# A change to a kernel

A Trainium2 kernel in raw Bass. Each change is traced through the code before it is run; then its result is given, and at the end why.

## The inputs

The reference program's inputs, by name, type and shape:

~~~text
x: float32 [1250, 1024]
src: int32 [40000]
dst: int32 [40000]
edge_type_8: int32 [40000]
L0_gnn_weight: float32 [8, 1024, 1024]
L0_gnn_root: float32 [1024, 1024]
L0_gnn_bias: float32 [1024]
L0_gnn_w_gate: float32 [2048, 1024]
L0_gnn_b_gate: float32 [1024]
L0_ffn_Wr: float32 [8, 1024]
L0_ffn_br: float32 [8]
L0_ffn_W1: float32 [8, 512, 1024]
L0_ffn_b1: float32 [8, 512]
L0_ffn_W2: float32 [8, 1024, 512]
L0_ffn_b2: float32 [8, 1024]
L0_ffn_gamma: float32 [1024]
L0_ffn_beta: float32 [1024]
~~~

## The kernel

This version passes the check below. Parts that the changes do not touch are left out, as marked.

~~~python
import itertools
from contextlib import ExitStack
import concourse.bass as bass
import concourse.mybir as mybir
from concourse.bass import IndirectOffsetOnAxis
F32 = mybir.dt.float32
F32R = mybir.dt.float32r
F16 = mybir.dt.float16
I32 = mybir.dt.int32
ALU = mybir.AluOpType
ACT = mybir.ActivationFunctionType
AX = mybir.AxisListType
P = 128
N, D, R, E, F = 1250, 1024, 8, 8, 512
HALF = 512
TILES = -(-N // P)
KD = D // P
KF = F // P
# ... lines 19 to 26 left out
BLOCKS = LONG_GROUPS * LONG + TILES * GROUP + TILES * SHORT
QUADS = 2 * LONG_GROUPS + SIDE_GROUPS
BLOCK_T = P
BLOCKS_T = (2 * N + E * (BLOCK_T - 1)) // BLOCK_T
TILES_T = BLOCKS_T
# ... lines 32 to 38 stand in the diff
CW = KD * HALF
PIECE = 1024
PIECES = CW // PIECE
EPS = 1e-5
Y_PAD = 1 << 20
# ... lines 44 to 50 left out
IN_FLIGHT = 8
# ... lines 52 to 57 stand in the diff
    ctx = ExitStack()
    with ctx:
        def sb(name, shape, dt=F32):
            return ctx.enter_context(nc.sbuf_tensor(name, shape, dt))
        def sem(name):
            return ctx.enter_context(nc.semaphore(name))
        y_dram = nc.dram_tensor("y_rows", (R * N, D), F32, kind="Internal").ap()
        zx_dram = nc.dram_tensor("zx_rows", (N, D), F32, kind="Internal").ap()
# ... lines 66 to 71 stand in the diff
        acc = sb("acc", [P, TILES, D])
# ... lines 73 to 81 left out
        stats = sb("stats", [P, 2, 2, 6])
# ... lines 83 to 101 left out
        psum = ctx.enter_context(nc.psum_tensor("psum", [P, 8, HALF], F32))
        bank = [psum[:, i, :] for i in range(8)]
# ... lines 104 to 106 left out
        landed = [sem(f"landed{i}") for i in range(SLOTS)]
        PLACED = [16 * len(range(i, EC, IN_FLIGHT)) for i in range(IN_FLIGHT)]
# ... lines 109 to 116 left out
            def link(ins):
                v_links[0] += 1
                ins.then_inc(v_chain, 1)
                v.wait_ge(v_chain, v_links[0])
            return link
        def transpose(pe, to, of, n=P):
            return pe.transpose(to, of, ident[:n, :n])
# ... lines 124 to 181 left out
            def ssem(name):
                return stage.enter_context(nc.semaphore(name))
# ... lines 184 to 324 left out
        index = acc[:, :, :].rearrange("p t d -> p (t d)")
# ... lines 326 to 335 left out
        two_f, part_f = carve(2 * BUCKETS), carve(1)
# ... lines 337 to 354 left out
        lane_i, lane_f, part_i = carve(P, I32), carve(P), carve(1, I32)
# ... lines 356 to 358 left out
        count_i, count_hi = carve(BUCKETS, I32), carve(BUCKETS, I32)
        spread = work[:, 2048:2048 + 2 * LOOK * P // 2].bitcast(F16).rearrange("p (s n) -> p s n", s=2)
# ... lines 361 to 370 stand in the diff
        X_PIECES = HALVES_E * PIECES
# ... lines 372 to 374 left out
        LO_PIECE, STORED_PIECE = ({(c + (m + d) // TILES, (m + d) % TILES): p for (c, m), p in EXPERT_PIECE.items()}
# ... lines 376 to 378 left out
        with ExitStack() as stage:
            def ssem(name):
                return stage.enter_context(nc.semaphore(name))
# ... lines 382 to 407 left out
            def _(sp):
# ... lines 409 to 434 left out
                def chunk(r, c, s):
                    for m in range(TILES):
# ... lines 437 to 455 left out
                        if m in (2, 4, 6, 8):
# ... lines 457 to 466 stand in the diff
                                for i in range(2):
                                    sp.wait_ge(x_stored[i], 16 * X_PIECES)
                            for t in {2: (0, 1, 2)}.get(m, (m,) if m > 2 else ()):
                                sp.dma_start(acc[:, t, :], bias[0:1, :].to_broadcast([P, D])).then_inc(bias_in, 16)
                chunk(0, 1, 1)
                for r in range(1, R):
# ... lines 473 to 479 stand in the diff
            def _(act):
# ... lines 481 to 836 left out
            def ssem(name):
                return stage.enter_context(nc.semaphore(name))
            def ssb(name, shape, dt=F32):
                return stage.enter_context(nc.sbuf_tensor(name, shape, dt))
# ... lines 841 to 999 left out
        with ExitStack() as stage:
            def ssem(name):
                return stage.enter_context(nc.semaphore(name))
            def ssb(name, shape, dt=F32):
                return stage.enter_context(nc.sbuf_tensor(name, shape, dt))
            x_s = ssb("x_s", [P, 2, D])
# ... lines 1006 to 1019 left out
            def load_rows(sp, m):
                at = slice(m * P, m * P + rows(m))
                sp.dma_start(x_s[:rows(m), m % 2, :], x[at, :]).then_inc(x_in[m % 2], 16)
                sp.dma_start(z_s[:rows(m), m % 2, :], zx_dram[at, :]).then_inc(zx_in[m % 2], 16)
# ... lines 1024 to 1031 stand in the diff
                    raw_free(sp, PIECES * (CH_GATEU + 1) + q)
# ... lines 1033 to 1035 left out
                sp.dma_start(br_bc[:, :], br[0:1, :].to_broadcast([P, E])).then_inc(wr_in, 16)
                sp.dma_start(b1_sb[:, :, :], b1).then_inc(wr_in, 16)
                load_rows(sp, 1)
                for m in range(2, TILES):
                    store_rows(sp, m - 2)
                    sp.wait_ge(x1_stored[m % 2], 16 * (m // 2))
                    load_rows(sp, m)
                store_rows(sp, TILES - 2)
# ... lines 1044 to 1050 stand in the diff
                    act.wait_ge(done, m + 1)
# ... lines 1052 to 1195 left out
        COLS = 2 * TILES
        routing = ctx.enter_context(ExitStack())
        def route_sb(name, shape, dt=F32):
            return routing.enter_context(nc.sbuf_tensor(name, shape, dt))
        weight_of = route_sb("weight_of", [P, 2, TILES])
        token_at, row_at = route_sb("token_at", [P, TILES_T], I32), route_sb("row_at", [P, TILES_T], I32)
# ... lines 1202 to 1208 stand in the diff
        t_in = [sem(f"e_t{i}") for i in range(TOKEN_SLOTS)]
        def token_slot(b):
            return t_s[:, b % TOKEN_SLOTS, :] if b % TOKEN_SLOTS < 2 else w_raw[:, 0, :]
        def gather_tokens(pool, b):
            pool.indirect_dma_start(token_slot(b), None, t_dram, IndirectOffsetOnAxis(ap=token_at[:, b:b + 1], axis=0),
                                    bounds_check=N - 1, oob_is_err=False).then_inc(t_in[b % TOKEN_SLOTS], 16)
        ringing = ctx.enter_context(ExitStack())
        ring = ringing.enter_context(nc.sbuf_tensor("ring", [P, 2, 2, 2, CW], F32R))
# ... lines 1217 to 1220 left out
        with ExitStack() as stage:
            def ssem(name):
                return stage.enter_context(nc.semaphore(name))
            def ssb(name, shape, dt=F32):
                return stage.enter_context(nc.sbuf_tensor(name, shape, dt))
# ... lines 1226 to 1229 left out
            over, same = ssb("over", [P, TILES, E, E]), ssb("same", [P, TILES, E, E])
            rank, chosen = ssb("rank", [P, TILES, E]), ssb("chosen", [P, COLS, E])
# ... lines 1232 to 1237 left out
            place, place_i = ssb("place", [P, COLS]), ssb("place_i", [P, COLS], I32)
            low_i, high_i = ssb("low_i", [P, COLS], I32), ssb("high_i", [P, COLS], I32)
            low_f, high_f = ssb("low_f", [P, COLS]), ssb("high_f", [P, COLS])
            later = ring[:, 1, :, :, :].rearrange("p a b n -> p (a b n)")
            hot_low = later[:, 0:COLS * P].rearrange("p (c n) -> p c n", c=COLS)
# ... lines 1243 to 1249 stand in the diff
            past = ssb("past", [P, BLOCKS_T, E - 1])
            used, last, turn = ssb("used", [P, E]), ssb("last", [P, E]), ssb("turn", [P, E])
            match, by_end, turn_i = ssb("match", [P, E, E]), ssb("by_end", [P, E, E]), ssb("turn_i", [P, BLOCKS_T], I32)
            made, exp_in, exp_out = ssem("r_made"), ssem("r_expin"), ssem("r_expout")
# ... lines 1254 to 1257 left out
            def _(pool):
                pool.memset(r_tri[:, :], 1.0).then_inc(made, 1)
                pool.memset(r_ones[:, :], 1.0).then_inc(made, 1)
# ... lines 1261 to 1271 stand in the diff
            @block.sync
# ... lines 1273 to 1278 left out
                act.activation(ex[:, :], low[:, :], ACT.Exp).then_inc(exp_out, 1)
# ... lines 1280 to 1286 stand in the diff
                pe.wait_ge(hot_ready, 1)
                for c in range(COLS):
# ... lines 1289 to 1299 left out
            def _(v):
# ... lines 1301 to 1303 left out
                link(v.tensor_tensor(lg, lg, br_bc[:, :].unsqueeze(1).to_broadcast([P, TILES, E]), ALU.add))
                v.reduce_max(top[:, :], lg, axis=AX.X)
# ... lines 1306 to 1312 stand in the diff
                link(v.tensor_copy(lane_f[:, :], lane_i[:, :]))
                link(v.tensor_scalar(before[:, :, :], before[:, :, :], 0.0, None, ALU.is_lt))
# ... lines 1315 to 1344 left out
                link(v.tensor_tensor(start[:, :], block_end[:, :], blocks_f[:, :], ALU.subtract))
                link(v.tensor_tensor(past[:, :, :], lane_f[:, 0:BLOCKS_T].unsqueeze(2).to_broadcast([P, BLOCKS_T, E - 1]),
# ... lines 1347 to 1352 stand in the diff
                link(v.tensor_tensor(prefix[:, :, :], prefix[:, :, :], chosen[:, :, :], ALU.mult))
                link(v.reduce_sum(place[:, :], prefix[:, :, :], axis=AX.X))
# ... lines 1355 to 1405 left out
                v.tensor_scalar(par_of[:, :], turn_i[:, :], 1, None, ALU.bitwise_and)
                v.reduce_sum(turn[:, :], match[:, :, :], axis=AX.X)
# ... lines 1408 to 1427 stand in the diff
                return stage.enter_context(nc.semaphore(name))
            def ssb(name, shape, dt=F32):
                return stage.enter_context(nc.sbuf_tensor(name, shape, dt))
            tT_hi, tT_lo = ssb("tT_hi", [P, KD, P], F32R), ssb("tT_lo", [P, KD, P], F32R)
            h_raw, hT_s = w_raw[:, 1, 0:F], w_raw[:, 1, F:2 * F].rearrange("p (f n) -> p f n", f=KF)
# ... lines 1433 to 1439 stand in the diff
            s1_done, o_first, s2_done, o_read, o_added = (
# ... lines 1441 to 1463 stand in the diff
                for at in B2_AT:
                    sp.dma_start(o_s[at:at + E, 0, :], b2).then_inc(b2_in, 16)
                for n in range(HALVES_E):
                    if n == 2:
                        for i in range(2):
# ... lines 1469 to 1474 stand in the diff
                        if n % 2 == 0:
                            end = sp.value_load(end_of[0:1, k - 2:k - 1], min_val=1, max_val=BLOCKS_T + 1)
                            row = sp.value_load(row_of[0:1, k:k + 1], min_val=0, max_val=(HALVES_E - 2) * P)
                        sp.wait_ge(done, end)
# ... lines 1479 to 1527 stand in the diff
                    act.wait_ge(t_free, b + 1)
                    if b >= 1:
# ... lines 1530 to 1544 stand in the diff
                    if b >= 1:
                        act.wait_ge(h_lo, b)
                    for f in range(KF):
                        i = act.activation(hT_s[:, f, :], bank[5][:, f * P:(f + 1) * P], ACT.Relu,
# ... lines 1549 to 1587 stand in the diff
                    for q in range(2):
                        v.wait_ge(t_hi, 2 * b + q + 1)
                        v.tensor_tensor(tT_lo[:, 4 * q:4 * q + 4, :], four(2 + q, P),
                                        tT_hi[:, 4 * q:4 * q + 4, :].bitcast(F32), ALU.subtract).then_inc(t_lo, 1)
                def hidden_rows(b):
                    v.wait_ge(s1_done, b + 2)
                    if b >= 1:
                        v.wait_ge(th_done, b)
# ... lines 1596 to 1649 stand in the diff
                    pe.wait_ge(t_in[b % TOKEN_SLOTS], 16 * (b // TOKEN_SLOTS + 1))
# ... lines 1651 to 1655 left out
                def first(b, par, need):
# ... lines 1657 to 1659 left out
                    pe.wait_ge(w1_ready, need)
                    n = 0
                    for x_, k2 in ((tT_hi, 0), (tT_hi, 1), (tT_lo, 0)):
                        for k in range(KD):
                            w_ = ring[:, bass.ds(par, 1), 0, k2, k * F:(k + 1) * F].rearrange("p o n -> p (o n)")
# ... lines 1665 to 1684 stand in the diff
                        pe.wait_ge(relu_done, b)
# ... lines 1686 to 1704 stand in the diff
                now = None
                for b in range(BLOCKS_T):
                    before = now
                    now = (pe.value_load(par_of[0:1, b:b + 1], min_val=0, max_val=1),
                           pe.value_load(need_of[0:1, b:b + 1], min_val=1, max_val=E))
# ... lines 1710 to 1723 stand in the diff
# ... lines 1724 to 1763 left out
~~~

## The check

Each version is built for the chip and then run in the instruction-level simulator with its race detector on. The run must end, and the outputs must be finite and agree with the reference within bounds. A version can fail by a data race, a semaphore race, a deadlock, NaN or inf, wrong values, a read of memory that it has not written, or a refusal by the build. The simulator fills memory that was never written with NaN and refuses most reads of bytes that still belong to an earlier tile. The race detector takes semaphore waits and drains, with what follows from them, as order. Queue order serves between TensorE's matmuls and transposes, except in the row-tile case below; on another engine it does not order a compute instruction's write after an earlier compute instruction's read, whatever the distance. It also counts as data races, when nothing orders them, two engines on one PSUM bank and 32-partition quadrant, reads included; two matmuls from different row tiles of one tiling mode into one bank and quadrant; and two Pool instructions in which different Q7 cores both read or both write the same 16 partitions, the cores being counted from each operand's start partition. A wait on an engine's compute instruction covers its earlier compute instructions. Most reads of SBUF or PSUM bytes last written under another tensor's name are refused, padding included.

## Change 1, to the kernel above

~~~diff
--- before.py
+++ after.py
@@ -32,7 +32,7 @@
 LISTS = TILES_T + TILES_T % 2
 HALVES_E = 2 * E
 RING = 4
-B2_AT = (0, 32, 64)
+B2_AT = (0, 32)
 B2_K = 72
 BUCKETS = TILES * R
 CHUNKS_R, CH_ROOT, CH_GATEX, CH_GATEU, CH_EXP = 2 * R, 2 * R, 2 * R + 2, 2 * R + 4, 2 * R + 6
@@ -52,6 +52,9 @@
 SLOTS = 8
 PASSES = QUADS // 2
 UNITS = 4 * TILES
+FIRST_LATE = BLOCKS_T - 8
+PAIRS = TILES // 2
+RSQRT_SEED = float(0x5F3759DF)
 def rows(m):
     return min(P, N - m * P)
 def program(nc, x, src, dst, etype, wchunks, bias, b_gate, wr, br, b1, b2, gamma, beta, out):
@@ -66,6 +69,7 @@
         t_dram = nc.dram_tensor("t_rows", (N, D), F32, kind="Internal").ap()
         sum_dram = nc.dram_tensor("sum_rows", ((TILES + 1) * P, D), F32, kind="Internal").ap()
         sorted_dram = nc.dram_tensor("sorted_rows", (BLOCKS * P, 3), F32, kind="Internal").ap()
+        x1_dram = nc.dram_tensor("x1_rows", (N, D), F32, kind="Internal").ap()
         we_dram = nc.dram_tensor("split_experts", (HALVES_E * P, 2 * CW), F32, kind="Internal").ap()
         local_dram = nc.dram_tensor("local_rows", (3 * P, P), F16, kind="Internal").ap()
         w_raw = sb("w_raw", [P, 2, PIECE])
@@ -361,10 +365,7 @@
         l_rec = work[:, 2048:2048 + 3 * BLOCKS].rearrange("p (j w) -> p j w", w=3)
         zeros = work[:, 7 * HALF:8 * HALF]
         ZERO_CHUNK = 2
-        def zero_steps(c, m):
-            if c not in (ZERO_CHUNK, ZERO_CHUNK + 1):
-                return ()
-            return ((m, c - ZERO_CHUNK),) + (((TILES, c - ZERO_CHUNK),) if m == TILES - 1 else ())
+        SPARE_ROWS = ((N, P), (N + P, (TILES + 1) * P - N - P))
         used[0] = first_reused
         x_raw = carve(2 * PIECE).rearrange("p (s n) -> p s n", s=2)
         x_hi, x_lo = (carve(2 * PIECE, F32R).rearrange("p (s n) -> p s n", s=2) for _ in range(2))
@@ -457,10 +458,11 @@
                             q = m // 2 + 1
                             raw_free(sp, 4 * (c + 1) + q)
                             load_piece(sp, c + 1 + q // 4, q % 4)
-                        for t, h in zero_steps(c, m):
-                            if (t, h) == (0, 0):
-                                sp.wait_ge(zero_made, 1)
-                            sp.dma_start(sum_dram[t * P:(t + 1) * P, h * HALF:(h + 1) * HALF], zeros).then_inc(zeroed, 16)
+                        if (c, m) == (ZERO_CHUNK, 0):
+                            sp.wait_ge(zero_made, 1)
+                            for at, n in SPARE_ROWS:
+                                for h in range(2):
+                                    sp.dma_start(sum_dram[at:at + n, h * HALF:(h + 1) * HALF], zeros[:n, :]).then_inc(zeroed, 16)
                         if c == RELATION_CHUNKS - 1:
                             if m == 2:
                                 sp.wait_ge(sorted_in, 16)
@@ -473,7 +475,7 @@
                     for s in range(2):
                         chunk(r, 2 * r + s, s)
                 sp.wait_ge(bias_in, 16 * TILES)
-                sp.wait_ge(zeroed, 32 * (TILES + 1))
+                sp.wait_ge(zeroed, 32 * len(SPARE_ROWS))
                 for i in range(4):
                     sp.wait_ge(y_stored[i], 16 * 5 * R)
             @block.scalar
@@ -1024,8 +1026,9 @@
             def store_rows(sp, m):
                 sp.wait_ge(t_ready, m + 1)
                 at = slice(m * P, m * P + rows(m))
-                sp.dma_start(out[at, :], x_s[:rows(m), m % 2, :]).then_inc(x1_stored[m % 2], 16)
+                sp.dma_start(x1_dram[at, :], x_s[:rows(m), m % 2, :]).then_inc(x1_stored[m % 2], 16)
                 sp.dma_start(t_dram[at, :], acc[:rows(m), m, :]).then_inc(t_stored, 16)
+                sp.dma_start(sum_dram[at, :], acc[:rows(m), m, :]).then_inc(t_stored, 16)
             @block.sync
             def _(sp):
                 for q in range(2, PIECES):
@@ -1044,7 +1047,7 @@
                 store_rows(sp, TILES - 1)
                 for i in range(2):
                     sp.wait_ge(x1_stored[i], 16 * (TILES // 2))
-                sp.wait_ge(t_stored, 16 * TILES)
+                sp.wait_ge(t_stored, 32 * TILES)
             @block.scalar
             def _(act):
                 def hi(m, done, out_sem, b):
@@ -1202,7 +1205,8 @@
         expert_of = route_sb("expert_of", [P, BLOCKS_T], I32)
         par_of, need_of = route_sb("par_of", [P, BLOCKS_T], I32), route_sb("need_of", [P, BLOCKS_T], I32)
         end_of, row_of = route_sb("end_of", [P, E], I32), route_sb("row_of", [P, E], I32)
-        route_w = route_sb("route_w", [P, TILES, B2_K])
+        bias_at = route_sb("bias_at", [P, BLOCKS_T], F32R)
+        bulk_at = route_sb("bulk_at", [P, TILES], I32)
         slot_w = route_sb("slot_w", [P, TILES_T])
         t_s = route_sb("t_s", [P, 2, D])
         TOKEN_SLOTS = 3
@@ -1243,7 +1247,8 @@
             hot_token = later[:, CW:CW + COLS * LISTS].rearrange("p (c n) -> p c n", c=COLS)
             hot_weight = later[:, 2 * CW:2 * CW + 2 * COLS * LISTS].rearrange("p (c h n) -> p c h n", c=COLS, h=2)
             hot_high = ssb("hot_high", [P, COLS, LISTS])
-            rounded = ssb("rounded", [P, TILES, E], F32R)
+            part_i, part_f = ssb("part_i", [P, 1], I32), ssb("part_f", [P, 1])
+            later_k, bulk_f = ssb("later_k", [P, TILES]), ssb("bulk_f", [P, TILES])
             part_w = ssb("part_w", [P, 2, COLS], F32R)
             listed, empty, tokens = ssb("listed", [P, TILES_T]), ssb("empty", [P, TILES_T]), ssb("tokens", [P, TILES_T])
             spare_row = ssb("spare_row", [P, 1])
@@ -1261,11 +1266,12 @@
                 pool.iota(lane_i[:, :], pattern=[[1, P]], base=0, channel_multiplier=0).then_inc(made, 1)
                 pool.iota(before_i[:, :, :], pattern=[[-1, E], [1, E]], base=0, channel_multiplier=0).then_inc(made, 1)
                 pool.iota(token_i[:, :], pattern=[[P, TILES]], base=1, channel_multiplier=1).then_inc(made, 1)
-                pool.wait_ge(made, 5)
+                pool.iota(part_i[:, :], pattern=[[0, 1]], base=0, channel_multiplier=1).then_inc(made, 1)
+                pool.wait_ge(made, 6)
                 pool.affine_select(out=r_tri[:, :], in_=r_tri[:, :], compare_op=ALU.is_gt, fill=0.0, base=0,
                                    pattern=[[1, P]], channel_multiplier=-1).then_inc(made, 1)
                 pool.memset(t_s[:, :, :], 0.0).then_inc(made, 1)
-                pool.wait_ge(made, 7)
+                pool.wait_ge(made, 8)
                 pool.wait_ge(token_ready, 1)
                 for b in range(TOKEN_SLOTS):
                     gather_tokens(pool, b)
@@ -1280,7 +1286,7 @@
             @block.tensor
             def _(pe):
                 flat = chosen[:, :, :].rearrange("p c e -> p (c e)")
-                pe.wait_ge(made, 6)
+                pe.wait_ge(made, 7)
                 pe.wait_ge(chosen_ready, 2)
                 pe.matmul(bank[0][:, 0:COLS * E], r_tri[:, :], flat, start=True, stop=True)
                 pe.matmul(bank[1][:, 0:COLS * E], r_ones[:, :], flat, start=True, stop=True).then_inc(counted, 1)
@@ -1306,7 +1312,9 @@
                 mine, other = lg.unsqueeze(3).to_broadcast(four_d), lg.unsqueeze(2).to_broadcast(four_d)
                 v.tensor_tensor(over[:, :, :, :], other, mine, ALU.is_gt)
                 v.tensor_tensor(same[:, :, :, :], other, mine, ALU.is_equal)
-                v.wait_ge(made, 6)
+                v.wait_ge(made, 7)
+                link(v.tensor_scalar(part_i[:, :], part_i[:, :], 31, None, ALU.bitwise_and))
+                v.tensor_copy(part_f[:, :], part_i[:, :])
                 v.tensor_copy(before[:, :, :], before_i[:, :, :])
                 v.tensor_copy(token_f[:, :], token_i[:, :])
                 v.memset(ones_c[:, :], 1.0)
@@ -1347,6 +1355,7 @@
                                      start[:, 1:E].unsqueeze(1).to_broadcast([P, BLOCKS_T, E - 1]), ALU.is_ge))
                 link(v.reduce_sum(listed[:, 0:BLOCKS_T], past[:, :, :], axis=AX.X))
                 v.tensor_copy(expert_of[:, :], listed[:, 0:BLOCKS_T])
+                v.tensor_scalar(bias_at[:, :], listed[:, 0:BLOCKS_T], part_f[:, 0:1], None, ALU.is_equal)
                 link(v.tensor_tensor(prefix[:, :, :], prefix[:, :, :], running[:, :, :].rearrange("p e c -> p c e"), ALU.add))
                 link(v.scalar_tensor_tensor(out=prefix[:, :, :], in0=start[:, :].unsqueeze(1).to_broadcast([P, COLS, E]),
                                             scalar=float(BLOCK_T), in1=prefix[:, :, :], op0=ALU.mult, op1=ALU.add))
@@ -1408,20 +1417,14 @@
                 link(v.reduce_sum(last[:, :], by_end[:, :, :], axis=AX.X))
                 v.tensor_scalar(row_of[:, :], turn[:, :], float(2 * P), None, ALU.mult)
                 v.tensor_scalar(end_of[:, :], last[:, :], float(BLOCKS_T + 1), None, ALU.add)
-                link(v.memset(route_w[:, :, :], 0.0))
-                for k in range(2):
-                    of = chosen[:, k * TILES:(k + 1) * TILES, :]
-                    i = v.tensor_tensor(of, of, weight_of[:, k, :].unsqueeze(2).to_broadcast([P, TILES, E]), ALU.mult)
-                link(i)
-                link(v.tensor_tensor(rank[:, :, :], chosen[:, 0:TILES, :], chosen[:, TILES:COLS, :], ALU.add))
-                link(v.tensor_copy(rounded[:, :, :], rank[:, :, :]))
-                for k in range(2):
-                    v.tensor_copy(route_w[:, :, B2_AT[k]:B2_AT[k] + E], rounded[:, :, :].bitcast(F32))
-                v.tensor_tensor(route_w[:, :, B2_AT[2]:B2_AT[2] + E], rank[:, :, :], rounded[:, :, :].bitcast(F32), ALU.subtract)
+                link(v.tensor_tensor(later_k[:, :], place[:, 0:TILES], place[:, TILES:COLS], ALU.max))
+                link(v.tensor_scalar(later_k[:, :], later_k[:, :], float(FIRST_LATE * BLOCK_T), float(Y_PAD), ALU.is_ge, ALU.mult))
+                link(v.scalar_tensor_tensor(out=bulk_f[:, :], in0=token_f[:, :], scalar=-1.0, in1=later_k[:, :],
+                                            op0=ALU.add, op1=ALU.add))
+                v.tensor_copy(bulk_at[:, :], bulk_f[:, :])
                 v.wait_ge(weight_done, 1)
                 link(v.tensor_copy(slot_w[:, :], bank[3][:, 0:TILES_T]))
                 link(v.tensor_tensor(slot_w[:, :], slot_w[:, :], bank[3][:, LISTS:LISTS + TILES_T], ALU.add))
-        gamma_bc = t_s[:, 0, :]
         x1_shifted = sem("f_x1b")
         with ExitStack() as stage:
             def ssem(name):
@@ -1433,7 +1436,12 @@
             hT_hi, hT_lo = ssb("hT_hi", [P, KF, P], F32R), ssb("hT_lo", [P, KF, P], F32R)
             o_s = ssb("o_s", [P, 2, D])
             b2_s = ssb("b2_s", [B2_K, D], F32R)
-            rwT = ssb("rwT", [B2_K, 2, P], F32R)
+            gamma_bc = ssb("gamma_bc", [P, D])
+            GROUPS_L = PAIRS + 4
+            aggr_of = ssb("aggr_of", [P, 3 * GROUPS_L, 2])
+            var_of, recip_of, w_of = (ssb(n, [P, 3]) for n in ("var_of", "recip_of", "w_of"))
+            rstd_of = ssb("rstd_of", [P, 3 * GROUPS_L])
+            sum_of, shift_of = ssb("sum_of", [P, PAIRS]), ssb("shift_of", [P, PAIRS])
             t_free = ssem("e_tfree")
             t_hi, t_lo, h_copied, th_done, relu_done, h_hi, h_lo = (
                 ssem("e_thi"), ssem("e_tlo"), ssem("e_hcopy"), ssem("e_th"), ssem("e_relu"), ssem("e_hhi"), ssem("e_hlo"))
@@ -1441,23 +1449,40 @@
                 ssem("e_s1"), ssem("e_ofirst"), ssem("e_s2"), ssem("e_oread"), ssem("e_ostored"))
             w1_ready, w2_ready, const_in = ssem("e_w1"), ssem("e_w2"), ssem("e_const")
             b2_zero, b2_in, b2_hi, b2_ready = ssem("e_b2z"), ssem("e_b2in"), ssem("e_b2hi"), ssem("e_b2")
-            rw_turned, rw_copied, rb_done, rb_added = ssem("e_rwt"), ssem("e_rwc"), ssem("e_rb"), ssem("e_rba")
-            aggr_of, var_of, std_of = ssb("aggr_of", [P, TILES, 2]), ssb("var_of", [P, TILES]), ssb("std_of", [P, TILES])
-            recip_of, w_of, rstd_of = ssb("recip_of", [P, TILES]), ssb("w_of", [P, TILES]), ssb("rstd_of", [P, TILES])
-            var_ready, std_ready, centred, rstd_ready, scaled, stored = (
-                ssem("f_var"), ssem("f_std"), ssem("f_cent"), ssem("f_rstd"), ssem("f_scaled"), ssem("f_stored"))
-            o_got = landed + [ssem("f_o8"), ssem("f_o9")]
-            GOT = [p + 16 * len(range(i, BLOCKS, SLOTS)) for i, p in enumerate(PLACED)] + [0, 0]
-            TAIL_GROUPS = ((8, 10), (0, 3), (3, 6), (6, 8))
-            TAIL_ORDER = [m for lo, hi in TAIL_GROUPS for m in range(lo, hi)]
+            bulk_in, bulk_stored = ssem("f_bin"), ssem("f_bst")
+            odd_sums, odd_stats = ssem("f_osum"), ssem("f_ostat")
+            centred, rstd_ready, scaled = ssem("f_cent"), ssem("f_rstd"), ssem("f_scaled")
+            g_in, late_x1_in = ([ssem(f"f_{n}{i}") for i in range(2)] for n in ("gin", "lxin"))
+            y_ready, y_placed = ssem("f_y"), ssem("f_yput")
             block = stage.enter_context(nc.Block())
             LAST = BLOCKS_T - 1
-            LAST_TILES = range(*TAIL_GROUPS[0])
-            y_ready = ssem("f_y")
-            def sum_here(m):
-                return ring[:, 0, 0, 0, (m - LAST_TILES[0]) * D:(m - LAST_TILES[0] + 1) * D][:rows(m), :].bitcast(F32)
-            def x1_rows(m):
-                return (t_s[:, 1, :] if m == LAST_TILES[0] else w_raw[:, 0, :])[:rows(m), :]
+            LATE = BLOCKS_T - FIRST_LATE
+            BULK_LOAD, BULK_NORM, BULK_SCALE = FIRST_LATE + 1, FIRST_LATE + 2, FIRST_LATE + 3
+            KEPT = LATE - 2
+            def slot_no(f):
+                i = f - FIRST_LATE
+                return i % 2 if i < KEPT else i - KEPT + 2
+            def landings(f):
+                return 16 * ((f - FIRST_LATE) // 2 + 1)
+            def turn(f):
+                return (f - FIRST_LATE) % 2
+            def sum_slot(f):
+                n = slot_no(f)
+                return acc[:, 2 + n, :] if n < 2 else acc[:, 6 + n, :]
+            def x1_slot(f):
+                n = slot_no(f)
+                return acc[:, n, :] if n < 2 else t_s[:, n - 2, :]
+            def bulk_slot(m):
+                return acc[:rows(m), 4 + m % 6, :]
+            def column(m):
+                return 3 * (m // 2) + m % 2
+            def late_column(f):
+                i = f - FIRST_LATE
+                return 3 * (i + 1) + 2
+            def last_hidden(b):
+                if b == LAST:
+                    return tT_hi[:, 0:KF, :], tT_lo[:, 0:KF, :]
+                return hT_hi[:, :, :], hT_lo[:, :, :]
             @block.sync
             def _(sp):
                 sp.wait_ge(b2_zero, 1)
@@ -1469,6 +1494,8 @@
                             sp.wait_ge(t_in[i], 16)
                     if 2 <= n < RING:
                         load_half(sp, n, n * P)
+                    if n == RING:
+                        sp.dma_start(gamma_bc[:, :], gamma[0:1, :].to_broadcast([P, D])).then_inc(const_in, 16)
                     if n >= RING:
                         done = s2_done if n % 2 else s1_done
                         k = n // 2
@@ -1479,49 +1506,93 @@
                         load_half(sp, n, row + n % 2 * P)
                     sp.wait_ge(half_in[n % RING], 16 * (n // RING + 1))
                     sp.sem_inc(w2_ready if n % 2 else w1_ready)
-                sp.wait_ge(t_free, BLOCKS_T)
-                sp.dma_start(gamma_bc, gamma[0:1, :].to_broadcast([P, D])).then_inc(const_in, 16)
-                sp.wait_ge(x1_shifted, 16 * TILES)
-                for m in LAST_TILES:
-                    sp.dma_start(x1_rows(m), out[m * P:m * P + rows(m), :]).then_inc(const_in, 16)
-                sp.wait_ge(o_added, 16 * (BLOCKS_T - 3))
-                for m in LAST_TILES:
-                    sp.dma_start(sum_here(m), sum_dram[m * P:m * P + rows(m), :]).then_inc(o_got[m], 16)
-                for n, m in enumerate(LAST_TILES):
-                    sp.wait_ge(y_ready, n + 1)
-                    sp.dma_start(out[m * P:m * P + rows(m), :], acc[:rows(m), m, :]).then_inc(const_in, 16)
-                sp.wait_ge(const_in, 16 * (1 + 2 * len(LAST_TILES)))
+                sp.wait_ge(const_in, 16)
             @block.gpsimd
             def _(pool):
                 pool.memset(o_s[:, 0, :], 0.0).then_inc(b2_zero, 1)
-                def gather(b):
-                    pool.wait_ge(t_free, b - TOKEN_SLOTS + 1)
-                    gather_tokens(pool, b)
                 def scatter(b):
                     pool.wait_ge(o_read, 2 * b + 2)
                     if b >= 1:
                         pool.wait_ge(o_added, 16 * b)
+                    if 0 <= b + 1 - BULK_LOAD < PAIRS:
+                        pool.wait_ge(bulk_in, 32 * (b + 2 - BULK_LOAD))
+                    if b == LAST - 1:
+                        pool.wait_ge(g_in[turn(b)], landings(b))
                     pool.indirect_dma_start(sum_dram, IndirectOffsetOnAxis(ap=row_at[:, b:b + 1], axis=0), o_s[:, b % 2, :], None,
                                             compute_op=ALU.add).then_inc(o_added, 16)
+                def gather_sums(f, landed_blocks):
+                    if FIRST_LATE + 2 <= f < FIRST_LATE + KEPT:
+                        pool.wait_ge(y_placed, 16 * (f - FIRST_LATE - 1))
+                    elif f >= FIRST_LATE + KEPT:
+                        pool.wait_ge(bulk_stored, 32 * (PAIRS - 1 if f < LAST else PAIRS))
+                    pool.wait_ge(o_added, 16 * landed_blocks)
+                    if f >= FIRST_LATE + 2:
+                        pool.wait_ge(g_in[turn(f)], landings(f - 2))
+                    pool.indirect_dma_start(sum_slot(f), None, sum_dram, IndirectOffsetOnAxis(ap=row_at[:, f:f + 1], axis=0))\
+                        .then_inc(g_in[turn(f)], 16)
+                def gather_x1(f):
+                    if FIRST_LATE + 2 <= f < FIRST_LATE + KEPT:
+                        pool.wait_ge(y_ready, f - FIRST_LATE - 1)
+                    elif f >= FIRST_LATE + KEPT:
+                        pool.wait_ge(t_free, BLOCKS_T)
+                    if f >= FIRST_LATE + 2:
+                        pool.wait_ge(late_x1_in[turn(f)], landings(f - 2))
+                    pool.indirect_dma_start(x1_slot(f), None, x1_dram, IndirectOffsetOnAxis(ap=token_at[:, f:f + 1], axis=0),
+                                            bounds_check=N - 1, oob_is_err=False).then_inc(late_x1_in[turn(f)], 16)
+                def place(f):
+                    pool.wait_ge(y_ready, f - FIRST_LATE + 1)
+                    if f > FIRST_LATE:
+                        pool.wait_ge(y_placed, 16 * (f - FIRST_LATE))
+                    pool.indirect_dma_start(out, IndirectOffsetOnAxis(ap=token_at[:, f:f + 1], axis=0), sum_slot(f), None,
+                                            bounds_check=N - 1, oob_is_err=False).then_inc(y_placed, 16)
+                def store_bulk(m):
+                    if m == 0:
+                        pool.wait_ge(x1_shifted, 32 * TILES)
+                    pool.wait_ge(scaled, m + 1)
+                    pool.indirect_dma_start(out, IndirectOffsetOnAxis(ap=bulk_at[:rows(m), m:m + 1], axis=0), bulk_slot(m), None,
+                                            bounds_check=N - 1, oob_is_err=False, compute_op=ALU.add)\
+                        .then_inc(bulk_stored, 16)
+                def load_bulk(m):
+                    pool.dma_start(bulk_slot(m), sum_dram[m * P:m * P + rows(m), :]).then_inc(bulk_in, 16)
                 for b in range(BLOCKS_T):
                     if b < TILES:
-                        pool.dma_start(out[b * P:b * P + rows(b), :], beta[0:1, :].to_broadcast([rows(b), D]),
+                        pool.dma_start(x1_dram[b * P:b * P + rows(b), :], beta[0:1, :].to_broadcast([rows(b), D]),
                                        accum_op=ALU.add).then_inc(x1_shifted, 16)
+                    if b == TILES:
+                        pool.wait_ge(x1_shifted, 16 * TILES)
+                    if TILES <= b < 2 * TILES:
+                        m = b - TILES
+                        pool.dma_start(out[m * P:m * P + rows(m), :], x1_dram[m * P:m * P + rows(m), :]).then_inc(x1_shifted, 16)
                     if b + TOKEN_SLOTS < BLOCKS_T:
-                        gather(b + TOKEN_SLOTS)
+                        pool.wait_ge(t_free, b + 1)
+                        gather_tokens(pool, b + TOKEN_SLOTS)
+                    if b - 4 >= FIRST_LATE:
+                        place(b - 4)
+                    if b - 2 >= FIRST_LATE:
+                        gather_x1(b - 2)
+                        gather_sums(b - 2, b - 1)
+                    if b == LAST:
+                        gather_x1(LAST - 1)
+                        gather_sums(LAST - 1, LAST - 1)
+                    if 0 <= b - BULK_LOAD < PAIRS:
+                        k = b - BULK_LOAD
+                        pool.wait_ge(o_added, 16 * (b - 1))
+                        if k >= 3:
+                            pool.wait_ge(bulk_stored, 32 * (k - 2))
+                        for m in (2 * k, 2 * k + 1):
+                            load_bulk(m)
+                    if BULK_SCALE <= b < BULK_SCALE + PAIRS:
+                        for m in range(2 * (b - BULK_SCALE), 2 * (b - BULK_SCALE) + 2):
+                            store_bulk(m)
                     if b >= 1:
                         scatter(b - 1)
-                scatter(LAST)
-                pool.wait_ge(x1_shifted, 16 * TILES)
-                pool.wait_ge(rb_added, 2 * TILES)
-                pool.wait_ge(o_added, 16 * BLOCKS_T)
-                for m in range(LAST_TILES[0]):
-                    pool.dma_start(acc[:rows(m), m, :], sum_dram[m * P:m * P + rows(m), :], accum_op=ALU.add)\
-                        .then_inc(o_got[m], 16)
-                for m in range(LAST_TILES[0]):
-                    pool.wait_ge(scaled, TAIL_ORDER.index(m) + 1)
-                    pool.dma_start(out[m * P:m * P + rows(m), :], acc[:rows(m), m, :], accum_op=ALU.add).then_inc(stored, 16)
-                pool.wait_ge(stored, 16 * LAST_TILES[0])
+                place(LAST - 3)
+                gather_x1(LAST)
+                gather_sums(LAST, LAST)
+                for f in range(LAST - 2, BLOCKS_T):
+                    place(f)
+                pool.wait_ge(y_placed, 16 * LATE)
+                pool.wait_ge(bulk_stored, 16 * TILES)
             @block.scalar
             def _(act):
                 def token_hi(b):
@@ -1530,15 +1601,17 @@
                         act.wait_ge(s1_done, b + 1)
                     for q in range(2):
                         act.activation(tT_hi[:, 4 * q:4 * q + 4, :], four(2 + q, P), ACT.Copy).then_inc(t_hi, 1)
-                def output(b):
-                    if b >= 2:
-                        act.wait_ge(o_added, 16 * (b - 1))
-                    elif b == 0:
-                        act.wait_ge(b2_ready, 1)
-                    act.wait_ge(o_first, b + 1)
-                    act.activation(o_s[:, b % 2, 0:HALF], bank[0], ACT.Copy, scale=slot_w[:, b:b + 1]).then_inc(o_read, 1)
-                    act.wait_ge(s2_done, b + 2)
-                    act.activation(o_s[:, b % 2, HALF:D], bank[1], ACT.Copy, scale=slot_w[:, b:b + 1]).then_inc(o_read, 1)
+                def output(b, q):
+                    if q == 0:
+                        if b >= 2:
+                            act.wait_ge(o_added, 16 * (b - 1))
+                        elif b == 0:
+                            act.wait_ge(b2_ready, 1)
+                        act.wait_ge(o_first, b + 1)
+                    else:
+                        act.wait_ge(s2_done, b + 2)
+                    act.activation(o_s[:, b % 2, q * HALF:(q + 1) * HALF], bank[q], ACT.Copy, scale=slot_w[:, b:b + 1])\
+                        .then_inc(o_read, 1)
                 def hidden(b):
                     act.wait_ge(b1_copied, b + 1)
                     act.wait_ge(th_done, b + 1)
@@ -1549,39 +1622,48 @@
                                            bias=b1_here[:, b % 2, f:f + 1])
                     i.then_inc(relu_done, 1)
                     act.wait_ge(relu_done, b + 1)
-                    if b >= 1:
+                    if 1 <= b < LAST:
                         act.wait_ge(s2_done, b + 1)
-                    act.activation(hT_hi[:, :, :], hT_s[:, :, :], ACT.Copy).then_inc(h_hi, 1)
+                    act.activation(last_hidden(b)[0], hT_s[:, :, :], ACT.Copy).then_inc(h_hi, 1)
                 def bias_of(b):
                     e = act.value_load(expert_of[0:1, b:b + 1], min_val=0, max_val=E - 1)
                     act.activation(b1_here[:, b % 2, :], b1_sb[:, bass.ds(e, 1), :].rearrange("p o f -> p (o f)"), ACT.Copy)\
                         .then_inc(b1_copied, 1)
-                def route_copy(m):
-                    act.wait_ge(rw_turned, m + 1)
-                    if m >= 2:
-                        act.wait_ge(rb_done, 2 * (m - 1))
-                    act.activation(rwT[:, m % 2, 0:rows(m)], bank[6][:B2_K, 0:rows(m)], ACT.Copy).then_inc(rw_copied, 1)
+                def odd_tile_stats(k):
+                    m, rm, spare = 2 * k + 1, rows(2 * k + 1), psum[:, 6:8, :].rearrange("p b n -> p (b n)")
+                    at = column(m)
+                    act.wait_ge(bulk_in, 32 * (k + 1))
+                    if k >= 1:
+                        act.wait_ge(odd_stats, k)
+                    act.activation(spare[:rm, :], bulk_slot(m), ACT.Copy, accum_out=sum_of[:rm, k:k + 1]).then_inc(odd_sums, 1)
+                    act.wait_ge(odd_sums, 2 * k + 1)
+                    act.activation(aggr_of[:rm, at, 0:1], sum_of[:rm, k:k + 1], ACT.Copy, scale=1.0 / D)
+                    act.activation(shift_of[:rm, k:k + 1], sum_of[:rm, k:k + 1], ACT.Copy, scale=-1.0 / (D * 32.0)).then_inc(odd_sums, 1)
+                    act.wait_ge(odd_sums, 2 * k + 2)
+                    act.activation(spare[:rm, :], bulk_slot(m), ACT.Square, bias=shift_of[:rm, k:k + 1], scale=1.0 / 32.0,
+                                   accum_out=aggr_of[:rm, at, 1:2]).then_inc(odd_stats, 1)
+                def scale_pair(k):
+                    act.wait_ge(rstd_ready, k + 1)
+                    act.wait_ge(centred, 2 * k + 2)
+                    for m in (2 * k, 2 * k + 1):
+                        act.activation(bulk_slot(m), bulk_slot(m), ACT.Copy, scale=rstd_of[:rows(m), column(m):column(m) + 1])\
+                            .then_inc(scaled, 1)
                 token_hi(0)
-                act.wait_ge(b2_in, 48)
+                act.wait_ge(b2_in, 16 * len(B2_AT))
                 act.activation(b2_s[:, :], o_s[:B2_K, 0, :], ACT.Copy).then_inc(b2_hi, 1)
                 for b in range(BLOCKS_T):
                     bias_of(b)
+                    if 0 <= b - BULK_NORM < PAIRS:
+                        odd_tile_stats(b - BULK_NORM)
                     if b + 1 < BLOCKS_T:
                         token_hi(b + 1)
+                    if 0 <= b - BULK_SCALE < PAIRS:
+                        scale_pair(b - BULK_SCALE)
                     if b >= 1:
-                        output(b - 1)
-                    if b % 2 == 0 and b // 2 < TILES:
-                        route_copy(b // 2)
+                        output(b - 1, 0)
                     hidden(b)
-                output(LAST)
-                for g, (lo, hi) in enumerate(TAIL_GROUPS):
-                    act.wait_ge(var_ready, g + 1)
-                    act.activation(std_of[:, lo:hi], var_of[:, lo:hi], ACT.Sqrt).then_inc(std_ready, 1)
-                    act.wait_ge(rstd_ready, g + 1)
-                    for m in range(lo, hi):
-                        act.wait_ge(centred, TAIL_ORDER.index(m) + 1)
-                        o = acc[:rows(m), m, :]
-                        act.activation(o, o, ACT.Copy, scale=rstd_of[:rows(m), m:m + 1]).then_inc(scaled, 1)
+                    if b >= 1:
+                        output(b - 1, 1)
             @block.vector
             def _(v):
                 def token_lo(b):
@@ -1596,54 +1678,90 @@
                     v.tensor_copy(h_raw, bank[4]).then_inc(h_copied, 1)
                 def hidden_lo(b):
                     v.wait_ge(h_hi, b + 1)
-                    v.tensor_tensor(hT_lo[:, :, :], hT_s[:, :, :], hT_hi[:, :, :].bitcast(F32), ALU.subtract).then_inc(h_lo, 1)
-                def route_add(h):
-                    m, q = h // 2, h % 2
-                    v.wait_ge(rb_done, h + 1)
-                    at = acc[:rows(m), m, q * HALF:(q + 1) * HALF]
-                    v.tensor_tensor(at, at, bank[7][:rows(m), :], ALU.add).then_inc(rb_added, 1)
+                    hi, lo = last_hidden(b)
+                    v.tensor_tensor(lo, hT_s[:, :, :], hi.bitcast(F32), ALU.subtract).then_inc(h_lo, 1)
                 link = chained(v)
+                def half_stats(of, rm, q):
+                    return v.bn_stats(stats[:rm, 0, q, :], of[:, q * HALF:(q + 1) * HALF])
+                def moments(of, rm, at):
+                    for q in range(2):
+                        i = half_stats(of, rm, q)
+                    link(i)
+                    link(v.bn_aggr(aggr_of[:rm, at, :], stats[:rm, 0, :, :]))
+                def inverse_std(lo, hi):
+                    r, w, x = recip_of[:, 0:hi - lo], w_of[:, 0:hi - lo], var_of[:, 0:hi - lo]
+                    link(v.tensor_scalar(x, aggr_of[:, lo:hi, 1], EPS, None, ALU.add))
+                    link(v.tensor_scalar(r.bitcast(I32), x.bitcast(I32), -0.5, RSQRT_SEED, ALU.mult, ALU.add))
+                    for n in range(3):
+                        link(v.tensor_tensor(w, r, r, ALU.mult))
+                        link(v.scalar_tensor_tensor(out=w, in0=x, scalar=-0.5, in1=w, op0=ALU.mult, op1=ALU.mult))
+                        to = r if n < 2 else rstd_of[:, lo:hi]
+                        i = v.scalar_tensor_tensor(out=to, in0=w, scalar=1.5, in1=r, op0=ALU.add, op1=ALU.mult)
+                        if n < 2:
+                            link(i)
+                    return i
+                def centre(of, rm, at):
+                    return v.scalar_tensor_tensor(out=of, in0=of, scalar=aggr_of[:rm, at, 0:1], in1=gamma_bc[:rm, :],
+                                                  op0=ALU.subtract, op1=ALU.mult)
+                def finish(f):
+                    of, at = sum_slot(f), late_column(f)
+                    link(centre(of, P, at))
+                    v.wait_ge(late_x1_in[turn(f)], landings(f))
+                    v.scalar_tensor_tensor(out=of, in0=of, scalar=rstd_of[:, at:at + 1], in1=x1_slot(f),
+                                           op0=ALU.mult, op1=ALU.add).then_inc(y_ready, 1)
+                def late_moments(f):
+                    v.wait_ge(g_in[turn(f)], landings(f))
+                    moments(sum_slot(f), P, late_column(f))
+                def late_tile(f):
+                    late_moments(f)
+                    at = late_column(f)
+                    link(inverse_std(at, at + 1))
+                    finish(f)
+                def before_hidden(k):
+                    if 0 <= k < PAIRS:
+                        v.wait_ge(bulk_in, 32 * (k + 1))
+                        moments(bulk_slot(2 * k), P, column(2 * k))
+                    if 1 <= k < PAIRS:
+                        late_moments(FIRST_LATE + k - 1)
+                def behind_hidden(k):
+                    if 0 <= k < PAIRS:
+                        v.wait_ge(odd_stats, k + 1)
+                        i = inverse_std(3 * k, 3 * k + 3)
+                        i.then_inc(rstd_ready, 1)
+                        v.wait_ge(rstd_ready, k + 1)
+                        for m in (2 * k, 2 * k + 1):
+                            centre(bulk_slot(m), rows(m), column(m)).then_inc(centred, 1)
+                    if 1 <= k < PAIRS:
+                        finish(FIRST_LATE + k - 1)
                 v.memset(aggr_of[:, :, :], 0.0)
                 token_lo(0)
                 v.wait_ge(b2_hi, 1)
                 at = slice(B2_AT[1], B2_AT[1] + E)
                 v.tensor_tensor(b2_s[at, :], o_s[at, 0, :], b2_s[at, :].bitcast(F32), ALU.subtract).then_inc(b2_ready, 1)
                 for b in range(BLOCKS_T):
+                    if b == BULK_NORM:
+                        v.wait_ge(const_in, 16)
                     hidden_rows(b)
                     if b + 1 < BLOCKS_T:
                         token_lo(b + 1)
-                    if 1 <= b <= 2 * TILES:
-                        route_add(b - 1)
+                    before_hidden(b - BULK_NORM)
+                    if b == LAST:
+                        late_tile(LAST - 3)
                     hidden_lo(b)
-                for g, (lo, hi) in enumerate(TAIL_GROUPS):
-                    for m in range(lo, hi):
-                        rm = rows(m)
-                        v.wait_ge(o_got[m], GOT[m] + 16)
-                        if m in LAST_TILES:
-                            link(v.tensor_tensor(acc[:rm, m, :], acc[:rm, m, :], sum_here(m), ALU.add))
-                        for q in range(2):
-                            i = v.bn_stats(stats[:rm, m % 2, q, :], acc[:rm, m, q * HALF:(q + 1) * HALF])
-                        link(i)
-                        link(v.bn_aggr(aggr_of[:rm, m, :], stats[:rm, m % 2, :, :]))
-                    if g == 0:
-                        v.wait_ge(const_in, 16 * (1 + len(LAST_TILES)))
-                    if g == 1:
-                        for m in LAST_TILES:
-                            v.wait_ge(scaled, TAIL_ORDER.index(m) + 1)
-                            o = acc[:rows(m), m, :]
-                            v.tensor_tensor(o, o, x1_rows(m), ALU.add).then_inc(y_ready, 1)
-                    s, std, r, w = var_of[:, lo:hi], std_of[:, lo:hi], recip_of[:, lo:hi], w_of[:, lo:hi]
-                    v.tensor_scalar(s, aggr_of[:, lo:hi, 1], EPS, None, ALU.add).then_inc(var_ready, 1)
-                    for m in range(lo, hi):
-                        o = acc[:rows(m), m, :]
-                        v.scalar_tensor_tensor(out=o, in0=o, scalar=aggr_of[:rows(m), m, 0:1], in1=gamma_bc[:rows(m), :],
-                                               op0=ALU.subtract, op1=ALU.mult).then_inc(centred, 1)
-                    v.wait_ge(std_ready, g + 1)
-                    link(v.reciprocal(r, std))
-                    link(v.tensor_tensor(w, r, r, ALU.mult))
-                    link(v.tensor_tensor(w, w, s, ALU.mult))
-                    link(v.tensor_scalar(w, w, -0.5, 1.5, ALU.mult, ALU.add))
-                    v.tensor_tensor(rstd_of[:, lo:hi], w, r, ALU.mult).then_inc(rstd_ready, 1)
+                    behind_hidden(b - BULK_NORM)
+                late_tile(LAST - 2)
+                f = LAST - 1
+                v.wait_ge(o_read, 2 * LAST)
+                v.wait_ge(g_in[turn(f)], landings(f))
+                link(v.tensor_tensor(sum_slot(f), sum_slot(f), o_s[:, f % 2, :], ALU.add))
+                late_tile(f)
+                f = LAST
+                v.wait_ge(g_in[turn(f)], landings(f))
+                for q in range(2):
+                    v.wait_ge(s2_done if q else o_first, BLOCKS_T + q)
+                    at = sum_slot(f)[:, q * HALF:(q + 1) * HALF]
+                    link(v.scalar_tensor_tensor(out=at, in0=bank[q], scalar=slot_w[:, f:f + 1], in1=at, op0=ALU.mult, op1=ALU.add))
+                late_tile(f)
             @block.tensor
             def _(pe):
                 def token_tile(b):
@@ -1665,20 +1783,25 @@
                             i = pe.matmul(bank[4], x_[:, k, :], w_, start=(n == 0), stop=(n == 3 * KD - 1))
                             n += 1
                     i.then_inc(s1_done, 1)
-                def second(b, par, need):
-                    pe.wait_ge(h_lo, b + 1)
+                def second(b, q, par, need):
                     if b >= 1:
-                        pe.wait_ge(o_read, 2 * b)
-                    pe.wait_ge(w2_ready, need)
-                    for q in range(2):
-                        n = 0
-                        for x_, k2 in ((hT_hi, 0), (hT_hi, 1), (hT_lo, 0)):
-                            for k in range(KF):
-                                at = k * D + q * HALF
-                                w_ = ring[:, bass.ds(par, 1), 1, k2, at:at + HALF].rearrange("p o n -> p (o n)")
-                                i = pe.matmul(bank[q], x_[:, k, :], w_, start=(n == 0), stop=(n == 3 * KF - 1))
-                                n += 1
-                        i.then_inc(s2_done if q else o_first, 1)
+                        pe.wait_ge(o_read, 2 * b - 1 + q)
+                    elif q == 0:
+                        pe.wait_ge(b2_ready, 1)
+                    pe.matmul(bank[q], bias_at[:B2_K, b:b + 1].to_broadcast([B2_K, P]), b2_s[:, q * HALF:(q + 1) * HALF],
+                              start=True, stop=False)
+                    if q == 0:
+                        pe.wait_ge(h_lo, b + 1)
+                        pe.wait_ge(w2_ready, need)
+                    hi, lo = last_hidden(b)
+                    n = 0
+                    for x_, k2 in ((hi, 0), (hi, 1), (lo, 0)):
+                        for k in range(KF):
+                            at = k * D + q * HALF
+                            w_ = ring[:, bass.ds(par, 1), 1, k2, at:at + HALF].rearrange("p o n -> p (o n)")
+                            n += 1
+                            i = pe.matmul(bank[q], x_[:, k, :], w_, start=False, stop=(n == 3 * KF))
+                    i.then_inc(s2_done if q else o_first, 1)
                 def hidden_transposed(b):
                     pe.wait_ge(h_copied, b + 1)
                     if b >= 1:
@@ -1686,19 +1809,6 @@
                     for f in range(KF):
                         i = transpose(pe, bank[5][:, f * P:(f + 1) * P], h_raw[:, f * P:(f + 1) * P])
                     i.then_inc(th_done, 1)
-                def route_turn(m):
-                    if m >= 1:
-                        pe.wait_ge(rw_copied, m)
-                    transpose(pe, bank[6][:B2_K, 0:rows(m)], route_w[:rows(m), m, :], rows(m)).then_inc(rw_turned, 1)
-                def route_bias(h):
-                    m, q = h // 2, h % 2
-                    pe.wait_ge(rw_copied, m + 1)
-                    if h == 0:
-                        pe.wait_ge(b2_ready, 1)
-                    else:
-                        pe.wait_ge(rb_added, h)
-                    pe.matmul(bank[7][:rows(m), :], rwT[:, m % 2, 0:rows(m)], b2_s[:, q * HALF:(q + 1) * HALF],
-                              start=True, stop=True).then_inc(rb_done, 1)
                 pe.sem_inc(s1_done)
                 pe.sem_inc(s2_done)
                 token_tile(0)
@@ -1710,14 +1820,13 @@
                     first(b, *now)
                     if b + 1 < BLOCKS_T:
                         token_tile(b + 1)
-                    if b % 2 == 0 and b // 2 < TILES:
-                        route_turn(b // 2)
                     if b >= 1:
-                        second(b - 1, *before)
-                    if 1 <= b <= 2 * TILES:
-                        route_bias(b - 1)
+                        second(b - 1, 0, *before)
                     hidden_transposed(b)
-                second(LAST, *now)
+                    if b >= 1:
+                        second(b - 1, 1, *before)
+                second(LAST, 0, *now)
+                second(LAST, 1, *now)
 _OUTS = [((N, D), "float32")]
 def kernel(**inputs):
     import numpy as np
~~~

### Trace

1. The hunks in order.
   - Constants: `B2_AT` loses 64; `FIRST_LATE`, `PAIRS` and `RSQRT_SEED` are new.
   - `x1_dram` is new.
   - `zero_steps` becomes `SPARE_ROWS`; the `zeroed` count changes.
   - `store_rows` writes `x1_dram`, `t_dram` and `sum_dram`; `t_stored` doubles.
   - Routing: `bias_at` and `bulk_at` replace `route_w`; one iota is added, so the `made` counts shift.
   - Expert stage: the bias goes through PE into banks 0 and 1. The norm tail becomes bulk pairs and late blocks, through `acc` slots and `g_in`, `late_x1_in`, `y_ready`, `y_placed`, `bulk_in`, `bulk_stored`.
   - `second` and `output` split by half; the route functions go.

2. Constants: `BLOCKS_T` = (2500 + 8·127)//128 = 27, so `FIRST_LATE` = 19, `LAST` = 26, `LATE` = 8, `KEPT` = 6, and `BULK_LOAD`/`NORM`/`SCALE` = 20/21/22. Pair 4 is scaled at b = 26, inside the loop.

3. Is `sum_dram` fully written? `SPARE_ROWS` covers 1250..1377 and 1378..1407, in two halves, so four DMAs give 64 = 32·2. Rows 0..1249 come from `acc` in `store_rows`, with 2·16·10 = 320 = `32 * TILES`. Closed.

4. `made`: two memsets and four iotas give 6, affine_select gives 7, the `t_s` memset 8. PE and Vector wait for 7, Pool for 6 and 8. The counts agree.

5. Bias. `part_f` is p & 31 and `bias_at` is 1 where that equals the expert. Rows e, 32+e and 64+e match; `b2_s` holds the rounded part at 0..7, the remainder at 32..39 and zero at 64..71, since `o_s[:, 0, :]` was memset and only two loads fill it. `b2_in` = 32 matches `len(B2_AT)`. The result is multiplied by `slot_w` in `output`, which weights the bias as well. The first matmul has `start=True`, the other twelve `start=False`, after `o_read` 2b-1+q. Each bank has only one group open, so two groups with `start=True` are never open at once in one bank and quadrant, which the Trainium skill's PSUM page rules out.

6. PSUM. `odd_tile_stats` writes banks 6 and 7 from ScalarE, fp32; the printed PE users of those banks are removed. Bank 0 is read by `output` after `o_first`, and by Vector for block 26 after `o_first` 27; bank 1 is read by Vector for block 26 after `s2_done` 28 (one initial increment). No conflict.

7. Last hidden block: `tT_hi[:, 0:KF]` is overwritten only after `th_done` 27, which PE issues after `first(26)` has read it; `tT_lo` follows `h_hi`. Closed.

8. Norm arithmetic. Square with scale 1/32 and bias -mean/32 sums to the variance for D = 1024. The seed plus three Newton steps is accurate; each step is linked. The largest column is `late_column(26)` = 26 of 27. For k from 1 to 4 `inverse_std(3k, 3k+3)` takes late block 18+k, whose moments `before_hidden` wrote. No NaN is visible, as `aggr_of` is memset.

9. Slots. Bulk tiles use acc 4..9, late sums acc 2, 3, then 8 and 9 for f = 25, 26. Pair 3 reuses acc 4, 5 after `bulk_stored` 32 at b = 23, when only two stores have been issued. `gather_sums(25)` waits for 128 with eight stores issued, f = 26 for 160. `gather_x1(25)` waits `t_free` 27 before writing `t_s`. Each count is the full sum of what was issued, so no intermediate value can pass it.

10. Can the queues lock? At Pool b = 23, `place(19)` needs `y_ready` 1, from Vector b = 22, which needs `bulk_in` 64 and gather 19, both from Pool b = 21. At Pool b = 26, `store_bulk(8)` needs `scale_pair(4)`, on ScalarE before `hidden(26)`, which needs `rstd_ready` 5 from Vector b = 25. `late_tile(23)` at Vector b = 26 needs gather 23 from Pool b = 25. No cycle.

11. Output rows. `out` receives the `x1_dram` copy (320 on `x1_shifted`), then bulk accumulates for tokens whose later place is below 19·128; others get +`Y_PAD` and are skipped. Late blocks are placed in order through `y_placed`, so a token's later block overwrites its partial row. Values look right.

12. Question: is each `gather_sums` read of `sum_dram` ordered against the next scatter's accumulate? At Pool b the order is `gather_sums(b - 2, b - 1)`, then perhaps loads, then `scatter(b - 1)`. The gather waits for all earlier scatters, which closes that direction. In the other, `scatter(b')` waits `o_read` 2b'+2, `o_added` 16b', `bulk_in` for b' = 19..23, and `g_in` only for b' = 25.

13. Take b = 25: gather 23 waits `o_added` 384 and is issued. Bulk loads ended at b = 24. Then `scatter(24)` waits `o_read` 50 and `o_added` 384, both reachable without gather 23. Its first waiter is `late_tile(23)`, at Vector b = 26; ScalarE's `output(24, 1)` at b = 25 has nothing behind it. So gather 23 and scatter 24 are unordered. The Trainium skill's DMA page says two DMAs through the same engine are not ordered, so Pool issue order does not serve. At b = 21..24 the wait is on `bulk_in`, a different DMA's completion; by that page it does not cover the gather either.

14. Do the rows overlap? Blocks 20 and 21 or 23 and 24 can belong to different experts, and a token is in two experts' lists, so its `sum_dram` row can be read by gather f and accumulated by scatter f+1. Padding rows also go to the spare area, and with unused final blocks those could be shared; how `row_at` assigns them is left out. The stale value read is harmless, since a later `place` overwrites it, but the accesses still share bytes without order.

15. Weighing: slots, counts, queues and values close. The gather of late sums against the following block's accumulating scatter lacks a wait; whether rows meet depends on the routing, so it is probable, not certain. Space grows by a few hundred bytes in the expert stage. The forecast is a data race on `sum_dram`, with passing a real possibility if the detector sees no shared rows.

Verdict before the run: it fails with a data race (chance of passing: 48 in 100).

### Result

The version passed the check. It also gave the right result on a Trainium2 chip.

## Why change 1 passed

A near version failed with a data race:

~~~text
RaceCondition: Single-core race (core 0)
READ(sum_rows) without proper synchronization with prior op WRITE(sum_rows) that updates e_ostored to 320, but this READ only waited on e_ostored >= 304. Both are SDMA packets (numbered per (queue, engine) ring, over the whole run, in the order their producers registered them): prior is packet #719 on SWDGE queue 0 (qPoolDynamic) engine 0; current is packets on SWDGE queue 0 (qPoolDynamic) engines 0,1,2,3,4,5,6,7,8,9,10,11,12,13,14,15 (#721 on engine 0): one is a single packet on engine 0 and the other is sprayed over several engines, of which that one is not known to move, alone, the bytes bo [cut]
[cut]
~~~

From that version to this one (the hunks that bear on the fault; 10 others are left out):

~~~diff
--- before.py
+++ after.py
@@ -1515,6 +1515,8 @@
                     if b >= 1:
                         pool.wait_ge(o_added, 16 * b)
+                    if 0 <= b + 1 - BULK_LOAD < PAIRS:
+                        pool.wait_ge(bulk_in, 32 * (b + 2 - BULK_LOAD))
                     if b == LAST - 1:
-                        pool.wait_ge(g_in[slot_no(b)], landings(b))
+                        pool.wait_ge(g_in[turn(b)], landings(b))
                     pool.indirect_dma_start(sum_dram, IndirectOffsetOnAxis(ap=row_at[:, b:b + 1], axis=0), o_s[:, b % 2, :], None,
                                             compute_op=ALU.add).then_inc(o_added, 16)
@@ -1565,12 +1569,17 @@
                     if b - 4 >= FIRST_LATE:
                         place(b - 4)
-                    if b == LAST:
-                        gather_x1(LAST - 1)
-                        gather_x1(LAST)
                     if b - 2 >= FIRST_LATE:
                         gather_x1(b - 2)
                         gather_sums(b - 2, b - 1)
                     if b == LAST:
+                        gather_x1(LAST - 1)
                         gather_sums(LAST - 1, LAST - 1)
+                    if 0 <= b - BULK_LOAD < PAIRS:
+                        k = b - BULK_LOAD
+                        pool.wait_ge(o_added, 16 * (b - 1))
+                        if k >= 3:
+                            pool.wait_ge(bulk_stored, 32 * (k - 2))
+                        for m in (2 * k, 2 * k + 1):
+                            load_bulk(m)
                     if BULK_SCALE <= b < BULK_SCALE + PAIRS:
                         for m in range(2 * (b - BULK_SCALE), 2 * (b - BULK_SCALE) + 2):
@@ -1578,16 +1587,11 @@
                     if b >= 1:
                         scatter(b - 1)
-                    if 0 <= b - BULK_LOAD < PAIRS:
-                        if b == BULK_LOAD:
-                            pool.wait_ge(o_added, 16 * FIRST_LATE)
-                        for m in (2 * (b - BULK_LOAD), 2 * (b - BULK_LOAD) + 1):
-                            load_bulk(m)
                 place(LAST - 3)
+                gather_x1(LAST)
                 gather_sums(LAST, LAST)
                 for f in range(LAST - 2, BLOCKS_T):
                     place(f)
                 pool.wait_ge(y_placed, 16 * LATE)
-                for i in range(6):
-                    pool.wait_ge(bulk_stored[i], 16 * len(range(i, TILES, 6)))
+                pool.wait_ge(bulk_stored, 16 * TILES)
             @block.scalar
             def _(act):
~~~

The place most easily broken is the plain load of whole tiles of `sum_dram` while blocks still accumulate into it.

In the near version, `scatter(b - 1)` came first. At b = 20 it issued `scatter(19)`, the twentieth increment of 16, which brings `o_added` to 320. The loads behind it waited only for `16 * FIRST_LATE` = 304. The message names the same numbers: a read that waited for 304 against a write that updates `e_ostored` to 320. Of the loads and gathers, only those loads waited for 304; the first gather waits for 320.

Here the loads stand before `scatter(b - 1)` and wait for `16 * (b - 1)`. At b = 20 that is 304, with exactly scatters 0 to 18 issued. At b = 24 it is 368, with scatters 0 to 22. `scatter` then waits `pool.wait_ge(bulk_in, 32 * (b + 2 - BULK_LOAD))`: 32 before `scatter(19)`, 160 before `scatter(23)`. Each load is thus fenced on both sides.

The deciding rule is in the message and on the Trainium skill's DMA page: a DMA's read is not ordered by issue after an earlier DMA's write, even through one engine, while a full completion count is an order.

The trace in hindsight. Step 13 went wrong. It said that the wait on `bulk_in` "does not cover the gather either". The Trainium skill's DMA page says that a semaphore increment lands only after every earlier write from that SDMA engine, and that on SWDGE all 16 engines post one. A full `bulk_in` therefore covers the gather issued before those loads, for `scatter(20)` to `scatter(23)`.

For gather 23 against `scatter(24)` no printed semaphore wait orders them. But the step used the page's sentence for a write followed by a read. Here a read comes first, and the same passage says that when a later descriptor completes, an earlier one on the same queue of the same SDMA engine has finished reading; across engines it promises no order. Likely that is why it is accepted; rows that do not meet in this run would also do, and no run separates the two.

Step 12 listed the `bulk_in` wait but never tested the loads against the scatters, the hazard it closes.

To carry over. When DMA reads of a DRAM tensor are moved among accumulating scatters, count the scatters already issued against the awaited value, and check that the next scatter waits for the reads, unless the packets that share bytes are in one ring, where a later write comes after an earlier read. Before calling a pair unordered, ask whether it is a read before a write or a write before a read, and what a later full count on the same engines implies.
